# Graph attention layer with GCN mixing, output projection, residual and layer normalisation

A Trainium2 kernel in raw Bass, and a series of changes to it. Each change is traced through the code, then its result is given.

The kernel works through `GROUPS` groups of `PAIRS` row blocks of 128 tokens, with two buffer slots and the first and last two groups unrolled around a hardware loop. The sync engine loads, PE multiplies into eight PSUM banks, Scalar takes the high halves, exponentials and biases, Vector takes the masking, transposes, low halves and statistics, and Pool takes masks, bias sums and inverse deviations. Large products are split into F32R high and low parts and summed as three matmuls. Raw semaphores order the engines, many of them counted per group, so that a wait value names the group it stands for. A second path, taken when the largest adjacency value exceeds 1, redoes each row block with all edge types.

## The inputs

The reference program's inputs, by name, type and shape:

~~~text
x: float32 [128, 64, 384]
adj: int32 [128, 64, 64]
L0_gnn_dep_emb_table: float32 [45, 64]
L0_gnn_W1_w: float32 [448, 384]
L0_gnn_W1_b: float32 [384]
L0_gnn_W2_w: float32 [448, 384]
L0_gnn_W2_b: float32 [384]
L0_gnn_gcn_w: float32 [384, 384]
L0_gnn_gcn_b: float32 [384]
L0_gnn_Wo_w: float32 [384, 384]
L0_gnn_Wo_b: float32 [384]
~~~

## The kernel

This version passes the check below. Parts that the changes do not touch are left out, as marked.

~~~python
from contextlib import ExitStack
import concourse.bass as bass
from concourse import mybir
F32 = mybir.dt.float32
F32R = mybir.dt.float32r
I32 = mybir.dt.int32
ALU = mybir.AluOpType
ACT = mybir.ActivationFunctionType
AX_X = mybir.AxisListType.X
AX_XY = mybir.AxisListType.XY
P = 128
SQUARE = 32
NEG = 1.0e9
EPS = 1e-5
WARM_UP = 384, 384, 192
SHARE = 256
def gnn_layernorm_kernel(nc, x, x_t, adj, adj_t, edge, biases, w1_t, w2_t, gcn_w, wo_w, wo_b, out):
    HID, TOKENS = x_t.shape
    NODES = adj.shape[2]
    EDIM, NTYPES = edge.shape[0], edge.shape[1] - 2 * HID
    C = HID // P
    PAIRS = 4
    GT = PAIRS * P
    GROUPS = TOKENS // GT
    HALVES = PAIRS // 2
    MIX = PAIRS * NODES
    LAST = GROUPS - 1
# ... lines 28 to 37 left out
    with ExitStack() as ctx:
        def sb(name, shape, dt=F32):
            return ctx.enter_context(nc.sbuf_tensor(name, shape, dt))
        def sem(name):
            return ctx.enter_context(nc.semaphore(name))
# ... lines 43 to 94 left out
        veps = sb("veps", [P, 3 * PAIRS])
        mhalf = sb("mhalf", [P, 3 * PAIRS])
        eps_sb = sb("eps_sb", [P, 3 * PAIRS])
        rstd = sb("rstd", [P, 3 * PAIRS])
        nmr = sb("nmr", [P, 3 * PAIRS])
        nmean = sb("nmean", [P, 1])
        adj_max = sb("adj_max", [P, PAIRS, NODES], I32)
        row_max = sb("row_max", [P, 1])
        all_max = sb("all_max", [1, 1])
        general = sb("general", [1, 1], I32)
        kinds = sb("kinds", [P, NTYPES], I32)
        ones = sb("ones", [P, 1])
        zero = sb("zero", [P, 1])
        c1_all = sb("c1_all", [P, C, NTYPES])
        c2_all = sb("c2_all", [P, C, NTYPES])
        c12_all = sb("c12_all", [P, C, NTYPES])
        u_all = sb("u_all", [P, C, NTYPES])
        r_all = sb("r_all", [P, C, NTYPES])
        k_all = sb("k_all", [P, NTYPES])
        xu_sb = sb("xu_sb", [P, NTYPES])
        xr_sb = sb("xr_sb", [P, NTYPES])
        onehot = sb("onehot", [P, NODES, NTYPES])
        pick_u = sb("pick_u", [P, NODES])
        pick_r = sb("pick_r", [P, P])
        edges = sb("edges", [P, NODES])
        u_sb = sb("u_sb", [P, C])
        u_diag = onehot[:].rearrange("p m t -> p (m t)")[:, PAIRS * HID:(PAIRS + 1) * HID]
        products = onehot[:].rearrange("p m t -> p (m t)")[:, 0:PAIRS * HID].rearrange("p (q d) -> p q d", d=HID)
        banks = ctx.enter_context(nc.psum_tensor("banks", [P, 8, 512], F32))
        bank = [banks[:, i, :] for i in range(8)]
        score = bank[0]
        SCORE0_BANK = bank[0], bank[7]
        GEMM_BANK = [bank[2], bank[3], bank[1]]
        PROJ_BANK = bank[4:7]
        PROJ1_BANK = bank[1:4]
        M_BANK = bank[4:7]
        U_BANK = bank[7]
        C_BANK = bank[3]
        C_WIDTH = 32
        WARM_BANK = bank[3]
        MIX_BANK = ((4, 4, 6), (5, 5, 7))
        BLOCKS = 0, 2, 1
        K_AT = C * NODES
# ... lines 138 to 164 left out
        c_mm = sem("c_mm")
        ngb_ready = sem("ngb_ready")
        c12_sb_ready = sem("c12_sb_ready")
        c2_ready = sem("c2_ready")
        c1_ready = sem("c1_ready")
        xt0_hi = sem("xt0_hi")
        xt0_lo = sem("xt0_lo")
        m_mm = sem("m_mm")
        m_hi_ready = sem("m_hi_ready")
        m_lo_ready = sem("m_lo_ready")
        rk_mm = sem("rk_mm")
        rk_ready = sem("rk_ready")
        gcn_hi_ready = sem("gcn_hi_ready")
        gcn_lo_ready = sem("gcn_lo_ready")
        u_mm = sem("u_mm")
        u_ready = sem("u_ready")
        u_sb_ready = sem("u_sb_ready")
        u_diag_ready = sem("u_diag_ready")
        wo_hi_ready = sem("wo_hi_ready")
        wo_lo_ready = sem("wo_lo_ready")
        xhi = sem("xhi")
        xlo = sem("xlo")
        negm = sem("negm")
        xb = sem("xb")
# ... lines 189 to 213 left out
        veps_ready = sem("veps_ready")
        rstd_ready = sem("rstd_ready")
        y_ready = sem("y_ready")
        nmr_ready = sem("nmr_ready")
        y_end = sem("y_end")
        veps_end = sem("veps_end")
        nmean_ready = sem("nmean_ready")
        centred = sem("centred")
        tail_ready = sem("tail_ready")
        kinds_ready = sem("kinds_ready")
        zero_ready = sem("zero_ready")
        c_all_mm = sem("c_all_mm")
        c_all_ready = sem("c_all_ready")
# ... lines 227 to 251 left out
        def is_general(eng):
            eng.wait_ge(general_ready, 1)
            return eng.value_load(general[0:1, 0:1], min_val=0, max_val=1) > 0
        def f32(ap):
            return ap.bitcast(F32)
        def out_bank(g, q):
            if static(g, LAST - 2) and HALVES <= q:
                return bank[(3, 2)[q - HALVES]]
            if static(g, LAST - 1):
                return bank[(3, 1, 6, 7)[q]]
            if static(g, LAST):
                return bank[(3, 1, 2, 4)[q]]
            return bank[(1, 2, 3, 1)[q]]
        def gemm_bank(g):
            return [bank[2], bank[4], bank[5]] if static(g, LAST) else GEMM_BANK
        def column(g, q):
            return q + PAIRS * max(g - (LAST - 2), 0) if isinstance(g, int) else q
        def y_home(g, slot):
            if static(g, LAST):
                return xt_sb[:, 0].rearrange("p c t -> p (c t)").rearrange("p (q d) -> p q d", d=HID)
            return y_sb[:, slot]
        def hs_home(g):
            return (xt_hi[:, 0], xt_lo[:, 0]) if static(g, LAST - 1) else (hs_hi, hs_lo)
        def mixed(f):
            at, b0, b1 = MIX * (f % 2), MIX_BANK[0][f], MIX_BANK[1][f]
            halves = banks[:, b0:b1 + 1, at:at + MIX]
            return halves.rearrange("p h (q n) -> p h q n", n=NODES)
        def by_graph(row):
            return row.rearrange("p (q h n) -> p h q n", h=2, n=NODES)
        def run(eng, body):
            body(0, 0)
            body(1, 1)
            with eng.Fori(0, (GROUPS - 4) // 2) as i:
                body(2 * i + 2, 0)
                body(2 * i + 3, 1)
            body(LAST - 1, 0)
            body(LAST, 1)
        def static(g, n):
            return isinstance(g, int) and g == n
        def before(g, n):
            return not isinstance(g, int) or g < n
        def half(g, slot):
            return g // 2 if isinstance(g, int) else (g - slot) // 2
        STORES = [HALVES * (GROUPS // 2), HALVES * (GROUPS // 2 - 1) + PAIRS + 1]
        block = ctx.enter_context(nc.Block())
        @block.sync
        def _(sp):
            def load_adj(g, slot):
                for e in range(2):
                    sp.dma_start(adj_sb[e * NODES:(e + 1) * NODES, slot], adj_rows[g][e]).then_inc(adj_loaded[slot], 16)
# ... lines 302 to 305 left out
            for c in range(1, C):
                sp.dma_start(w2t_sb[:, c, 0:HID], w2_t[c * P:(c + 1) * P]).then_inc(w12_loaded[c], 16)
            sp.dma_start(xt_sb[:, 0, :, 0:GT // 2], xt_cols[0][:, :, 0:GT // 2]).then_inc(xt0_loaded, 16)
            sp.dma_start(xt_sb[:, 0, :, GT // 2:GT], xt_cols[0][:, :, GT // 2:GT]).then_inc(xt_loaded[0], 16)
            sp.dma_start(xt_sb[:, 1], xt_cols[1]).then_inc(xt_loaded[1], 16)
            sp.dma_start(x_sb[:, 0], x_rows[0]).then_inc(x_loaded[0], 16)
# ... lines 312 to 353 left out
            sp.wait_ge(y_ready, HALVES * (LAST - 2) + 1)
            sp.dma_start(out_rows[LAST][:, PAIRS - 1, 0:SHARE], y_home(LAST, 1)[:, PAIRS - 1, 0:SHARE]).then_inc(stored[1], 16)
            again = is_general(sp)
            for slot in range(2):
                sp.wait_ge(stored[slot], 1 + 16 * STORES[slot])
            with sp.If(again):
                sp.sem_inc(pair_stored, 1)
                with sp.Fori(0, TOKENS // P) as n:
                    sp.wait_ge(pair_stored, 1 + 16 * n)
                    sp.dma_start(xt_sb[:, 0, :, 0:P], xt_pair[n]).then_inc(pair_xt_loaded, 16)
                    sp.dma_start(x_sb[:, 0, 0, :], x_pair[n]).then_inc(pair_x_loaded, 16)
                    sp.dma_start(adj_sb[:, 0, 0, :], adj_pair[n]).then_inc(pair_adj_loaded, 16)
# ... lines 366 to 370 left out
        def _(pe):
            def three(acc, a_hi, a_lo, b_hi, b_lo, first, last):
                pe.matmul(acc, a_hi, b_hi, start=first, stop=False)
                pe.matmul(acc, a_hi, b_lo, start=False, stop=False)
                return pe.matmul(acc, a_lo, b_hi, start=False, stop=last)
            def proj(g, par, into=PROJ_BANK, parts=range(C * C)):
                for part in parts:
                    f, c = part // C, part % C
                    fs = slice(f * P, (f + 1) * P)
                    mm = three(into[f][:, 0:GT], m_hi[:, c, fs], m_lo[:, c, fs],
                               xt_hi[:, par, c, :], xt_lo[:, par, c, :], c == 0, c == C - 1)
                    if c == C - 1:
                        mm.then_inc(proj_mm, 1)
# ... lines 384 to 418 left out
                def pass_of(*streams):
                    for q in range(PAIRS):
                        for f, h in streams:
                            at = MIX * (f % 2)
                            rows = slice(h * NODES, (h + 1) * NODES)
                            for e in range(2):
                                mm = pe.matmul(
                                    bank[MIX_BANK[h][f]][e * NODES:(e + 1) * NODES, at + q * NODES:at + (q + 1) * NODES],
                                    x_sb[rows, par, q, f * P + e * NODES:f * P + (e + 1) * NODES],
                                    at_sb[rows, q * NODES:(q + 1) * NODES], start=True, stop=True)
                    return mm
# ... lines 430 to 432 left out
            def out(g, q):
# ... lines 434 to 437 left out
                elif q == PAIRS - 1 and static(g, LAST - 2):
                    pe.wait_ge(hslo, C * (g + 1) + 1)
                elif q == PAIRS - 1 and before(g, LAST - 2):
                    pe.wait_ge(added, PAIRS * g + 1)
                ts = slice(q * P, (q + 1) * P)
                high, low = hs_home(g)
                for n, c in enumerate(BLOCKS):
                    mm = three(out_bank(g, q)[:, 0:HID], high[:, c, ts], low[:, c, ts], wo_hi[:, c, :], wo_lo[:, c, :],
                               n == 0, n == C - 1)
                mm.then_inc(out_mm, 1)
            def warm(n):
                pe.matmul(WARM_BANK[:, 0:n], zero[:].to_broadcast([P, P]), zero[:].to_broadcast([P, n]),
                          start=True, stop=True)
            pe.wait_ge(warm_zero, 1)
            for n in WARM_UP:
                warm(n)
            def m_stage(c):
                pe.wait_ge(w12_loaded[c], 32)
                for d in range(C):
                    mm = pe.matmul(M_BANK[d][:, 0:HID + 1], w1t_sb[:, c, d * P:(d + 1) * P], w2t_sb[:, c, :],
                                   start=(c == 0), stop=(c == C - 1))
                    if c == C - 1:
                        mm.then_inc(m_mm, 1)
            def r_stage(d):
                for c in range(C):
                    for e in range(2):
                        at = d * P + e * NODES
                        pe.matmul(score[e * NODES:(e + 1) * NODES, d * NODES:(d + 1) * NODES],
                                  w2t_sb[:, c, at:at + NODES], c1_sb[:, c:c + 1].to_broadcast([P, NODES]),
                                  start=(c == 0), stop=(c == C - 1))
            pe.wait_ge(zero_column, 1)
            m_stage(0)
            for n in range(2):
                pe.wait_ge(edge_loaded[n], 16)
            pe.wait_ge(emb_ready, 1)
            pair = edge_pair[:].rearrange("p (n o) -> p n o", o=1).to_broadcast([2 * EDIM, 2, C_WIDTH])
            for c in range(C):
                mm = pe.matmul(C_BANK[:, 2 * c * C_WIDTH:2 * (c + 1) * C_WIDTH], edge_sb[:, NTYPES + c * P:NTYPES + (c + 1) * P],
                               pair, start=True, stop=True)
            mm.then_inc(c_mm, 1)
            pe.wait_ge(c2_ready, 2)
            for d in range(C):
                for e in range(2):
                    at = d * P + e * NODES
                    pe.matmul(M_BANK[d][e * NODES:(e + 1) * NODES, HID:HID + 1], w1t_sb[:, 0, at:at + NODES],
                              c2_sb[:, 0:1], start=False, stop=False)
            m_stage(1)
# ... lines 485 to 488 left out
            pe.wait_ge(c12_sb_ready, 1)
            pe.wait_ge(ones_ready, 1)
            pe.matmul(score[:, K_AT:K_AT + C], ones[:].to_broadcast([P, P]), c12_sb[:],
                      start=True, stop=True).then_inc(rk_mm, 1)
            pe.wait_ge(m_lo_ready, C)
            pe.wait_ge(u_sb_ready, 1)
            pe.wait_ge(xt0_lo, C)
            pe.wait_ge(xlo, 1)
            proj(0, 0, PROJ_BANK, range(C))
            pe.wait_ge(u_diag_ready, 1)
            pe.matmul(U_BANK[:, 0:HID], ones[:].to_broadcast([P, P]), u_diag, start=True, stop=True).then_inc(u_mm, 1)
            proj(0, 0, PROJ_BANK, range(C, C * C))
            pe.wait_ge(xlo, 2)
            proj(1, 1, PROJ1_BANK, range(2))
            def body(g, par):
                if not static(g, 0):
                    mix(g - 1, 1 - par)
# ... lines 506 to 530 left out
            pe.wait_ge(rowmax_ready, 1)
            pe.wait_ge(at_ready, GROUPS)
            pe.transpose(score[0:1, 0:P], row_max[:], ident[:]).then_inc(rowmax_mm, 1)
            with pe.If(is_general(pe)):
                for slot in range(2):
# ... lines 536 to 553 left out
                with pe.Fori(0, TOKENS // P) as n:
# ... lines 555 to 570 left out
                    pe.wait_ge(pair_pick, 6 * n + 3)
                    pe.matmul(score[:, 0:P], pick_r[:], ident[:], start=False, stop=True).then_inc(pair_score_mm, 1)
                    pe.wait_ge(pair_attn, n + 1)
                    pe.transpose(score[:, P:2 * P], attn[:, 0, :], ident[:]).then_inc(pair_turn_mm, 1)
                    pe.wait_ge(pair_at_ready, n + 1)
                    for f in range(C):
# ... lines 577 to 585 left out
        def _(act):
# ... lines 587 to 591 left out
            def split_x(g, slot):
                act.wait_ge(xt_loaded[slot], 16 * (half(g, slot) + 1))
                act.copy(xt_hi[:, slot], xt_sb[:, slot]).then_inc(xhi, 1)
            def project_out(g, of=PROJ_BANK, parts=range(C)):
                for f in parts:
                    act.wait_ge(proj_mm, C * g + f + 1)
                    act.activation(gt_sb[:, f, :], of[f][:, 0:GT], ACT.Identity,
                                   bias=r_sb[:, f:f + 1]).then_inc(gt_ready, 1)
            def row_terms(g):
                act.wait_ge(xu_ready, g + 1)
                act.activation(srow[:], xu_row[:], ACT.Identity, bias=k_sb[:, 0:1]).then_inc(srow_ready, 1)
            def normalise_last(g, slot, n, pairs):
                act.wait_ge(nmr_ready, n)
                for q in pairs:
                    at = column(g, q)
                    a = act.activation(y_home(g, slot)[:, q, :], y_home(g, slot)[:, q, :], ACT.Identity,
                                       bias=nmr[:, at:at + 1], scale=rstd[:, at:at + 1])
                a.then_inc(y_end, 1)
            act.wait_ge(xt0_loaded, 16)
            for c in range(C):
                act.copy(xt_hi[:, 0, c, 0:GT // 2], xt_sb[:, 0, c, 0:GT // 2]).then_inc(xt0_hi, 1)
            act.wait_ge(xt_loaded[0], 16)
            act.copy(xt_hi[:, 0, :, GT // 2:GT], xt_sb[:, 0, :, GT // 2:GT]).then_inc(xhi, 1)
            for d in range(C):
                act.wait_ge(m_mm, d + 1)
                act.copy(m_hi[:, d, :], M_BANK[d][:, 0:HID]).then_inc(m_hi_ready, 1)
            split_x(1, 1)
            act.wait_ge(gcn_loaded, 16)
            act.copy(gcn_hi[:], gcn_sb[:]).then_inc(gcn_hi_ready, 1)
            act.wait_ge(rk_ready, 2)
            project_out(0)
            row_terms(0)
            act.wait_ge(wo_loaded, 16)
            act.copy(wo_hi[:], wo_sb[:]).then_inc(wo_hi_ready, 1)
            def weigh(g):
                if static(g, 0):
                    act.wait_ge(masked_half, 3)
                else:
                    act.wait_ge(masked, 3 * (g + 1))
                for q in range(PAIRS):
                    if static(g, 0) and q == HALVES:
                        act.wait_ge(masked, 3)
                    a = act.activation(prob[:, q, :], rel[:, q, :], ACT.Exp, bias=nmax[:, q:q + 1],
                                       accum_out=psum_row[:, q:q + 1])
                a.then_inc(expd, 1)
            def split_z(g):
                act.wait_ge(mix_part, g + 1)
                for n, f in enumerate(BLOCKS):
                    if n == 1:
                        act.wait_ge(mix_mm, g + 1)
                    elif n == C - 1:
                        act.wait_ge(zlo, C * g + 1)
                    act.copy(by_graph(z_hi[:, f, :]), mixed(f)).then_inc(zhi, 1)
            def hidden(g):
                if static(g, 0):
                    act.wait_ge(ngb_ready, 1)
                else:
                    act.wait_ge(hslo, C * g)
                for f in range(C):
                    act.wait_ge(gemm_mm, C * g + f + 1)
                    act.activation(hs_home(g)[0][:, f, :], gemm_bank(g)[f][:, 0:GT], ACT.Relu,
                                   bias=gb_sb[:, f:f + 1]).then_inc(hshi, 1)
                    act.wait_ge(hshi, C * g + f + 1)
                    act.activation(less_sb[:, f, :], f32(hs_home(g)[0][:, f, :]), ACT.Identity,
                                   bias=ngb_sb[:, f:f + 1]).then_inc(less_ready, 1)
            def body(g, par):
                if static(g, 0):
# ... lines 659 to 668 left out
                    split_x(g + 2, par)
                if before(g, LAST):
                    project_out(g + 1)
                    row_terms(g + 1)
                else:
                    split_z(g)
                    normalise_last(LAST - 2, 1, 1, (0, 1))
                    normalise_last(LAST - 2, 1, 1, (2, 3))
                    hidden(g)
            run(act, body)
            normalise_last(LAST - 1, 0, 2, (0, 1))
            normalise_last(LAST - 1, 0, 3, (2, 3))
            for q in range(PAIRS - 1):
                normalise_last(LAST, 1, q + 4, (q,))
            end, at = y_home(LAST, 1)[:, PAIRS - 1, SHARE:HID], column(LAST, PAIRS - 1)
            act.wait_ge(nmean_ready, 1)
            act.activation(end, end, ACT.Identity, bias=nmean[:, 0:1]).then_inc(centred, 1)
            act.wait_ge(rstd_ready, LAST + 5)
            act.wait_ge(centred, 1)
            act.activation(end, end, ACT.Identity, bias=zero[:, 0:1], scale=rstd[:, at:at + 1]).then_inc(tail_ready, 1)
            act.wait_ge(tail_ready, 1)
            act.dma_start(out_rows[LAST][:, PAIRS - 1, SHARE:HID], end).then_inc(stored[1], 16)
            with act.If(is_general(act)):
                with act.Fori(0, TOKENS // P) as n:
# ... lines 693 to 695 left out
                    act.wait_ge(pair_turn_mm, n + 1)
                    act.copy(at_sb[:, 0:P], score[:, P:2 * P]).then_inc(pair_at_ready, 1)
                    act.wait_ge(pair_mix_mm, n + 1)
                    for f in range(C):
# ... lines 700 to 703 left out
        def _(dve):
            def row_products(g, slot):
                dve.wait_ge(x_loaded[slot], 16 * (half(g, slot) + 1))
                if not static(g, 0):
                    dve.wait_ge(srow_ready, g)
                for q in range(PAIRS):
                    a = dve.scalar_tensor_tensor(products[:, q, :], x_sb[:, slot, q, :], 1.0, u_row[:], ALU.mult, ALU.mult,
                                                 accum_out=xu_row[:, q:q + 1])
                a.then_inc(xu_ready, 1)
            def add_x(g, slot, q):
                if q == 0:
                    dve.wait_ge(xb, g + 1)
                dve.wait_ge(out_mm, PAIRS * g + q + 1)
                dve.tensor_tensor(y_home(g, slot)[:, q, :], out_bank(g, q)[:, 0:HID], y_home(g, slot)[:, q, :],
                                  ALU.add).then_inc(added, 1)
            def statistics(g, slot, q):
                dve.wait_ge(added, PAIRS * g + q + 1)
                dve.bn_stats(stats[:, q, :], y_home(g, slot)[:, q, :]).then_inc(statd, 1)
            def residual(g, slot, q):
                add_x(g, slot, q)
                statistics(g, slot, q)
            def moments(g, pairs):
                for q in pairs:
                    a = dve.bn_aggr(mv[:, column(g, q), :], stats[:, q, :])
                a.then_inc(aggrd, 1)
            def normalise(g, slot, n, pairs):
                dve.wait_ge(rstd_ready, n)
                for q in pairs:
                    at = column(g, q)
                    a = dve.tensor_scalar(y_home(g, slot)[:, q, :], y_home(g, slot)[:, q, :], mv[:, at, 0:1], rstd[:, at:at + 1],
                                          ALU.subtract, ALU.mult)
                a.then_inc(y_ready, 1)
            dve.memset(zero[:], 0.0).then_inc(warm_zero, 1)
            dve.memset(w2t_sb[:, 0, HID:HID + 1], 0.0).then_inc(zero_column, 1)
            dve.memset(attn[:], 0.0).then_inc(attn_zero, 1)
            dve.memset(ones[:], 1.0).then_inc(ones_ready, 1)
            dve.memset(adj_max[:], 0).then_inc(max_zero, 1)
            dve.memset(edge_pair[:], 0.0).then_inc(pair_zero, 1)
            dve.wait_ge(pair_zero, 1)
            dve.wait_ge(edge_loaded[0], 16)
            dve.tensor_copy(edge_pair[0:EDIM, 0:1], emb1_sb[:, 1:2])
            dve.tensor_copy(edge_pair[EDIM:2 * EDIM, 1:2], emb1_sb[:, 1:2]).then_inc(emb_ready, 1)
            dve.tensor_copy(emb2_sb, emb1_sb)
            dve.wait_ge(bias_loaded, 16)
            dve.tensor_scalar(ngb_sb[:], gb_sb, -1.0, None, ALU.mult).then_inc(ngb_ready, 1)
            dve.wait_ge(c_mm, 1)
            dve.tensor_tensor(w2t_sb[:, 1:C, HID], C_BANK[:, 3 * C_WIDTH:2 * C * C_WIDTH:2 * C_WIDTH], b2_sb[:, 1:C],
# ... lines 751 to 754 left out
            dve.wait_ge(c1_ready, 1)
            dve.tensor_tensor(c12_sb[:], c1_sb[:], c2_sb[:], ALU.mult).then_inc(c12_sb_ready, 1)
            for c in range(C):
                dve.wait_ge(xt0_hi, c + 1)
                dve.tensor_tensor(xt_lo[:, 0, c, 0:GT // 2], xt_sb[:, 0, c, 0:GT // 2],
                                  f32(xt_hi[:, 0, c, 0:GT // 2]), ALU.subtract).then_inc(xt0_lo, 1)
            for d in range(C):
                dve.wait_ge(m_hi_ready, d + 1)
                dve.tensor_tensor(m_lo[:, d, :], M_BANK[d][:, 0:HID], f32(m_hi[:, d, :]),
                                  ALU.subtract).then_inc(m_lo_ready, 1)
            dve.tensor_copy(u_sb[:], banks[:, 4:7, HID]).then_inc(u_sb_ready, 1)
            dve.wait_ge(ident_ready, 1)
            dve.wait_ge(u_sb_ready, 1)
            for d in range(C):
                a = dve.tensor_scalar(u_diag[:, d * P:(d + 1) * P], ident[:], u_sb[:, d:d + 1], None, ALU.mult)
            a.then_inc(u_diag_ready, 1)
            dve.wait_ge(rk_mm, 1)
            dve.tensor_copy(r_sb[:], score[:, 0:K_AT:NODES]).then_inc(rk_ready, 1)
            dve.tensor_reduce(k_sb[:], score[:, K_AT:K_AT + C], AX_X, ALU.add).then_inc(rk_ready, 1)
            dve.wait_ge(u_mm, 1)
            dve.tensor_copy(u_row[:], U_BANK[:, 0:HID]).then_inc(u_ready, 1)
            dve.wait_ge(u_ready, 1)
            row_products(0, 0)
            dve.wait_ge(gcn_hi_ready, 1)
            dve.tensor_tensor(gcn_lo[:], gcn_sb[:], f32(gcn_hi[:]), ALU.subtract).then_inc(gcn_lo_ready, 1)
            def most(slot):
                dve.tensor_tensor(adj_max[:], adj_max[:], adj_sb[:, slot], ALU.max).then_inc(adjmax, 1)
            def low_z(g):
                for n, f in enumerate(BLOCKS):
                    dve.wait_ge(zhi, C * g + n + 1)
                    for h in range(HALVES):
                        a = dve.tensor_tensor(by_graph(z_lo[:, f, :])[:, h], mixed(f)[:, h],
                                              by_graph(f32(z_hi[:, f, :]))[:, h], ALU.subtract)
                    a.then_inc(zlo, 1)
            def low_hidden(g, f):
                dve.wait_ge(less_ready, C * g + f + 1)
                dve.scalar_tensor_tensor(hs_home(g)[1][:, f, :], gemm_bank(g)[f][:, 0:GT], ngb_sb[:, f:f + 1],
                                         less_sb[:, f, :], ALU.max, ALU.subtract).then_inc(hslo, 1)
            def turn(g):
                dve.wait_ge(normed, 2 * (g + 1))
                dve.transpose(at_sb[:], weights[:].rearrange("p q n -> p (q n)")).then_inc(turned, 1)
                if static(g, LAST):
                    low_hidden(g - 1, 0)
                dve.wait_ge(turned, g + 1)
                crossed = at_sb[:].rearrange("p (q n) -> p q n", n=NODES)
                for to, of in ((1, 0), (0, 1), (3, 2), (2, 3)):
                    i, j = of % 2 * SQUARE, to % 2 * SQUARE
                    a = dve.transpose(crossed[to * SQUARE:(to + 1) * SQUARE, :, i:i + SQUARE],
                                      weights[of * SQUARE:(of + 1) * SQUARE, :, j:j + SQUARE])
                a.then_inc(at_ready, 1)
            def mask_scores(pairs, into, slot, done, count):
                qs = slice(pairs.start, pairs.stop)
                for q in pairs:
                    a = dve.scalar_tensor_tensor(rel[:, q, :], into[:, q * NODES:(q + 1) * NODES],
                                                 srow[:, q:q + 1], adj_sb[:, slot, q, :], ALU.add, ALU.mult)
                a.then_inc(done, 1)
                dve.wait_ge(done, count + 1)
                dve.tensor_tensor(rel[:, qs], rel[:, qs], neg_sb[:, slot, qs], ALU.add).then_inc(done, 1)
                dve.wait_ge(done, count + 2)
                dve.tensor_reduce(nmax[:, qs], rel[:, qs], AX_X, ALU.max, negate=True).then_inc(done, 1)
            def body(g, par):
                if not static(g, 0):
# ... lines 817 to 826 left out
                if not (static(g, 0) or static(g, 1) or static(g, LAST)):
                    dve.wait_ge(statd, PAIRS * (g - 1))
                if static(g, 0):
                    dve.wait_ge(max_zero, 1)
# ... lines 831 to 838 left out
                dve.tensor_tensor(weights[:], prob[:], rsum[:].rearrange("p (q o) -> p q o", o=1)
                                  .to_broadcast([P, PAIRS, NODES]), ALU.mult).then_inc(normed, 1)
                turn(g)
                if static(g, 1):
# ... lines 843 to 857 left out
                residual(g - 2, par, 3)
                dve.wait_ge(statd, PAIRS * (g - 1))
                moments(g - 2, range(PAIRS))
                low_z(g)
                residual(g - 1, 1 - par, 0)
                residual(g - 1, 1 - par, 1)
                dve.wait_ge(statd, PAIRS * (g - 1) + 2)
                moments(g - 1, (0, 1))
                dve.wait_ge(adjmax, GROUPS)
                dve.tensor_reduce(row_max[:], adj_max[:], AX_XY, ALU.max).then_inc(rowmax_ready, 1)
                for f in range(C):
                    low_hidden(g, f)
                residual(g - 1, 1 - par, 2)
                residual(g - 1, 1 - par, 3)
                dve.wait_ge(statd, PAIRS * g)
                moments(g - 1, (2, 3))
            run(dve, body)
            for q in range(PAIRS):
                residual(LAST, 1, q)
                dve.wait_ge(statd, PAIRS * LAST + q + 1)
                moments(LAST, (q,))
            end, at = y_home(LAST, 1)[:, PAIRS - 1, :], column(LAST, PAIRS - 1)
            dve.wait_ge(aggrd, LAST + 5)
            dve.tensor_scalar(veps[:, at:at + 1], mv[:, at, 1:2], EPS, None, ALU.add).then_inc(veps_end, 1)
            dve.tensor_scalar(nmean[:], mv[:, at, 0:1], -1.0, None, ALU.mult).then_inc(nmean_ready, 1)
            dve.wait_ge(rowmax_mm, 1)
            dve.tensor_reduce(all_max[:], score[0:1, 0:P], AX_X, ALU.max).then_inc(allmax_ready, 1)
            dve.wait_ge(allmax_ready, 1)
            dve.tensor_scalar(general[:], all_max[:], 1.0, None, ALU.is_gt).then_inc(general_ready, 1)
            dve.wait_ge(rstd_ready, LAST + 5)
            dve.tensor_scalar(end[:, 0:SHARE], end[:, 0:SHARE], mv[:, at, 0:1], rstd[:, at:at + 1],
                              ALU.subtract, ALU.mult).then_inc(y_ready, 1)
            with dve.If(is_general(dve)):
                dve.memset(ones[:], 1.0)
                dve.memset(pick_r[:], 0.0).then_inc(zero_ready, 1)
                dve.wait_ge(c_all_mm, 1)
                for n, (c_all, b_sb) in enumerate(((c1_all, b1_sb), (c2_all, b2_sb))):
# ... lines 895 to 898 left out
                dve.wait_ge(c_all_ready, 1)
                dve.tensor_tensor(c12_all[:], c1_all[:], c2_all[:], ALU.mult).then_inc(c12_ready, 1)
                dve.wait_ge(tables_mm, 1)
                for c in range(C):
# ... lines 903 to 908 left out
                def spread(row):
                    return row.rearrange("p (o t) -> p o t", o=1).to_broadcast([P, NODES, NTYPES])
                with dve.Fori(0, TOKENS // P) as n:
# ... lines 912 to 918 left out
                    for side, row in ((1, xr_sb), (0, xu_sb)):
# ... lines 920 to 926 left out
                        dve.wait_ge(pair_pick, done + 1)
                        dve.tensor_tensor(onehot[:], onehot[:], spread(row[:]), ALU.mult).then_inc(pair_pick, 1)
                        dve.wait_ge(pair_pick, done + 2)
                        if side:
# ... lines 931 to 941 left out
                    a.then_inc(pair_rel, 1)
                    dve.tensor_scalar(edges[:], adj_sb[:, 0, 0, :], 0, None, ALU.not_equal).then_inc(pair_rel, 1)
                    dve.wait_ge(pair_rel, 5 * n + 2)
                    dve.tensor_scalar(neg_sb[:, 0, 0, :], edges[:], NEG, -NEG, ALU.mult, ALU.add)
                    dve.tensor_tensor(rel[:, 0, :], rel[:, 0, :], edges[:], ALU.mult).then_inc(pair_rel, 1)
                    dve.wait_ge(pair_rel, 5 * n + 3)
                    dve.tensor_tensor(rel[:, 0, :], rel[:, 0, :], neg_sb[:, 0, 0, :], ALU.add).then_inc(pair_rel, 1)
                    dve.wait_ge(pair_rel, 5 * n + 4)
                    dve.tensor_reduce(nmax[:, 0:1], rel[:, 0, :], AX_X, ALU.max, negate=True).then_inc(pair_rel, 1)
                    dve.wait_ge(pair_exp, n + 1)
                    dve.reciprocal(rsum[:, 0:1], psum_row[:, 0:1]).then_inc(pair_rsum, 1)
# ... lines 953 to 964 left out
                    dve.wait_ge(pair_y, 3 * n + 2)
                    dve.bn_stats(stats[:, 0, :], y_sb[:, 0, 0, :]).then_inc(pair_y, 1)
                    dve.wait_ge(pair_y, 3 * (n + 1))
                    dve.tensor_copy(stats[:, 1, :], stats[:, 0, :])
                    dve.bn_aggr(mv[:, 0, :], stats[:, 0, :]).then_inc(pair_aggr, 1)
                    dve.wait_ge(pair_rstd, n + 1)
                    dve.tensor_scalar(y_sb[:, 0, 0, :], y_sb[:, 0, 0, :], mv[:, 0, 0:1], rstd[:, 0:1],
                                      ALU.subtract, ALU.mult).then_inc(pair_y_ready, 1)
        @block.gpsimd
        def _(pool):
            def split_x(g, slot):
                pool.wait_ge(xhi, g + 1)
                pool.tensor_tensor(xt_lo[:, slot], xt_sb[:, slot], f32(xt_hi[:, slot]),
                                   ALU.subtract).then_inc(xlo, 1)
            def mask(g, slot):
                pool.tensor_scalar(neg_sb[:, slot], adj_sb[:, slot], NEG, -NEG, ALU.mult, ALU.add).then_inc(negm, 1)
            def bias_x(g, slot):
                if static(g, LAST):
                    pool.wait_ge(y_last_loaded, 16)
                else:
                    pool.wait_ge(y_loaded[slot], 16 * (half(g, slot) + 1))
                pool.tensor_tensor(y_home(g, slot), y_home(g, slot),
                                   wob_sb[:].rearrange("p (o n) -> p o n", o=1).to_broadcast([P, PAIRS, HID]),
                                   ALU.add).then_inc(xb, 1)
            def inverse_std(n, g, qs):
                qs = slice(column(g, qs.start), column(g, qs.start) + qs.stop - qs.start)
                pool.wait_ge(aggrd, n)
                pool.tensor_tensor(veps[:, qs], mv[:, qs, 1], eps_sb[:, qs], ALU.add).then_inc(veps_ready, 1)
                pool.wait_ge(veps_ready, n)
                pool.tensor_tensor(rstd[:, qs], veps[:, qs], mhalf[:, qs], ALU.pow).then_inc(rstd_ready, 1)
            def shift(n, g, pairs):
                pool.wait_ge(rstd_ready, n)
                for q in pairs:
                    at = column(g, q)
                    a = pool.tensor_scalar(nmr[:, at:at + 1], mv[:, at, 0:1], rstd[:, at:at + 1], -1.0, ALU.mult, ALU.mult)
                a.then_inc(nmr_ready, 1)
            pool.memset(mhalf[:], -0.5)
            pool.memset(eps_sb[:], EPS)
            pool.iota(kinds[:], pattern=[[1, NTYPES]], base=0, channel_multiplier=0).then_inc(kinds_ready, 1)
            pool.memset(ident[:], 0.0).then_inc(ident_zero, 1)
            pool.wait_ge(ident_zero, 1)
            pool.affine_select(out=ident[:], in_=ident[:], compare_op=ALU.not_equal, fill=1.0, base=0,
                               pattern=[[-1, P]], channel_multiplier=1).then_inc(ident_ready, 1)
            pool.wait_ge(xhi, 1)
            pool.tensor_tensor(xt_lo[:, 0, :, GT // 2:GT], xt_sb[:, 0, :, GT // 2:GT],
                               f32(xt_hi[:, 0, :, GT // 2:GT]), ALU.subtract).then_inc(xlo, 1)
            split_x(1, 1)
            pool.wait_ge(adj_loaded[0], 32)
            mask(0, 0)
            pool.wait_ge(wob_loaded, 16)
            def body(g, par):
# ... lines 1016 to 1020 left out
                if static(g, 1):
                    pool.wait_ge(wo_hi_ready, 1)
                    pool.tensor_tensor(wo_lo[:], wo_sb[:], f32(wo_hi[:]), ALU.subtract).then_inc(wo_lo_ready, 1)
                    pool.wait_ge(xu_ready, g + 2)
                elif not (static(g, 0) or static(g, LAST)):
                    pool.wait_ge(y_ready, HALVES * (g - 1))
                if not static(g, 0):
                    bias_x(g - 1, 1 - par)
                if static(g, LAST):
                    bias_x(g, par)
                    inverse_std(g - 1, g - 2, slice(0, PAIRS))
                    shift(g - 1, g - 2, range(PAIRS))
                    for h in range(HALVES):
                        inverse_std(g + h, g - 1, slice(2 * h, 2 * h + 2))
                        shift(g + h, g - 1, (2 * h, 2 * h + 1))
                    return
                mask(g + 1, 1 - par)
                if before(g, LAST - 1):
                    split_x(g + 2, par)
            run(pool, body)
            for q in range(PAIRS - 1):
                inverse_std(LAST + 2 + q, LAST, slice(q, q + 1))
                shift(LAST + 2 + q, LAST, (q,))
            end = slice(column(LAST, PAIRS - 1), column(LAST, PAIRS - 1) + 1)
            pool.wait_ge(veps_end, 1)
            pool.tensor_tensor(rstd[:, end], veps[:, end], mhalf[:, end], ALU.pow).then_inc(rstd_ready, 1)
            with pool.If(is_general(pool)):
                with pool.Fori(0, TOKENS // P) as n:
                    pool.wait_ge(pair_aggr, n + 1)
                    pool.tensor_tensor(veps[:, 0:1], mv[:, 0, 1:2], eps_sb[:, 0:1], ALU.add).then_inc(pair_veps, 1)
                    pool.wait_ge(pair_veps, n + 1)
                    pool.tensor_tensor(rstd[:, 0:1], veps[:, 0:1], mhalf[:, 0:1], ALU.pow).then_inc(pair_rstd, 1)
def kernel(x, adj, L0_gnn_dep_emb_table, L0_gnn_W1_w, L0_gnn_W1_b, L0_gnn_W2_w, L0_gnn_W2_b,
           L0_gnn_gcn_w, L0_gnn_gcn_b, L0_gnn_Wo_w, L0_gnn_Wo_b):
# ... lines 1055 to 1060 left out
    def columns(b):
        return np.asarray(b).reshape(-1, P).T
# ... lines 1063 to 1077 left out
    for name, a in laid_out.items():
        a = np.ascontiguousarray(a)
        arrays[f"in_{name}_dram"] = a
        args.append(nc.dram_tensor(f"in_{name}_dram", a.shape, mybir.dt.from_np(a.dtype), kind="ExternalInput").ap())
    out = nc.dram_tensor("out_0_dram", x.shape, F32, kind="ExternalOutput").ap()
# ... lines 1083 to 1086 left out
~~~

## The check

Each version is built for the chip and then run in the instruction-level simulator with its race detector on. The run must end, and the outputs must be finite and agree with the reference within bounds. A version can fail by a data race (a PSUM bank conflict among them), a semaphore race, a deadlock, NaN or inf, wrong values, a read of memory that it has not written, or a refusal by the build. The simulator fills memory that was never written with NaN and refuses most reads of bytes that still belong to an earlier tile.

## Change 1, to the kernel above

~~~diff
--- before.py
+++ after.py
@@ -104,6 +104,7 @@
         general = sb("general", [1, 1], I32)
         kinds = sb("kinds", [P, NTYPES], I32)
         ones = sb("ones", [P, 1])
+        ones_r = sb("ones_r", [P, 1], F32R)
         zero = sb("zero", [P, 1])
         c1_all = sb("c1_all", [P, C, NTYPES])
         c2_all = sb("c2_all", [P, C, NTYPES])
@@ -118,7 +119,8 @@
         pick_r = sb("pick_r", [P, P])
         edges = sb("edges", [P, NODES])
         u_sb = sb("u_sb", [P, C])
-        u_diag = onehot[:].rearrange("p m t -> p (m t)")[:, PAIRS * HID:(PAIRS + 1) * HID]
+        u_hi = sb("u_hi", [P, HID], F32R)
+        u_lo = sb("u_lo", [P, HID], F32R)
         products = onehot[:].rearrange("p m t -> p (m t)")[:, 0:PAIRS * HID].rearrange("p (q d) -> p q d", d=HID)
         banks = ctx.enter_context(nc.psum_tensor("banks", [P, 8, 512], F32))
         bank = [banks[:, i, :] for i in range(8)]
@@ -179,6 +181,7 @@
         u_mm = sem("u_mm")
         u_ready = sem("u_ready")
         u_sb_ready = sem("u_sb_ready")
+        u_hi_ready = sem("u_hi_ready")
         u_diag_ready = sem("u_diag_ready")
         wo_hi_ready = sem("wo_hi_ready")
         wo_lo_ready = sem("wo_lo_ready")
@@ -451,9 +454,9 @@
             pe.wait_ge(warm_zero, 1)
             for n in WARM_UP:
                 warm(n)
-            def m_stage(c):
+            def m_stage(c, blocks=range(C)):
                 pe.wait_ge(w12_loaded[c], 32)
-                for d in range(C):
+                for d in blocks:
                     mm = pe.matmul(M_BANK[d][:, 0:HID + 1], w1t_sb[:, c, d * P:(d + 1) * P], w2t_sb[:, c, :],
                                    start=(c == 0), stop=(c == C - 1))
                     if c == C - 1:
@@ -466,7 +469,7 @@
                                   w2t_sb[:, c, at:at + NODES], c1_sb[:, c:c + 1].to_broadcast([P, NODES]),
                                   start=(c == 0), stop=(c == C - 1))
             pe.wait_ge(zero_column, 1)
-            m_stage(0)
+            m_stage(0, range(C - 1))
             for n in range(2):
                 pe.wait_ge(edge_loaded[n], 16)
             pe.wait_ge(emb_ready, 1)
@@ -475,6 +478,7 @@
                 mm = pe.matmul(C_BANK[:, 2 * c * C_WIDTH:2 * (c + 1) * C_WIDTH], edge_sb[:, NTYPES + c * P:NTYPES + (c + 1) * P],
                                pair, start=True, stop=True)
             mm.then_inc(c_mm, 1)
+            m_stage(0, range(C - 1, C))
             pe.wait_ge(c2_ready, 2)
             for d in range(C):
                 for e in range(2):
@@ -496,7 +500,8 @@
             pe.wait_ge(xlo, 1)
             proj(0, 0, PROJ_BANK, range(C))
             pe.wait_ge(u_diag_ready, 1)
-            pe.matmul(U_BANK[:, 0:HID], ones[:].to_broadcast([P, P]), u_diag, start=True, stop=True).then_inc(u_mm, 1)
+            pe.matmul(U_BANK[:, 0:HID], ones_r[:].to_broadcast([P, P]), u_hi[:], start=True, stop=False)
+            pe.matmul(U_BANK[:, 0:HID], ones_r[:].to_broadcast([P, P]), u_lo[:], start=False, stop=True).then_inc(u_mm, 1)
             proj(0, 0, PROJ_BANK, range(C, C * C))
             pe.wait_ge(xlo, 2)
             proj(1, 1, PROJ1_BANK, range(2))
@@ -737,6 +742,7 @@
             dve.memset(w2t_sb[:, 0, HID:HID + 1], 0.0).then_inc(zero_column, 1)
             dve.memset(attn[:], 0.0).then_inc(attn_zero, 1)
             dve.memset(ones[:], 1.0).then_inc(ones_ready, 1)
+            dve.wait_ge(ones_ready, 1)
             dve.memset(adj_max[:], 0).then_inc(max_zero, 1)
             dve.memset(edge_pair[:], 0.0).then_inc(pair_zero, 1)
             dve.wait_ge(pair_zero, 1)
@@ -765,8 +771,14 @@
             dve.tensor_copy(u_sb[:], banks[:, 4:7, HID]).then_inc(u_sb_ready, 1)
             dve.wait_ge(ident_ready, 1)
             dve.wait_ge(u_sb_ready, 1)
+            dve.tensor_copy(ones_r[:], ones[:])
             for d in range(C):
-                a = dve.tensor_scalar(u_diag[:, d * P:(d + 1) * P], ident[:], u_sb[:, d:d + 1], None, ALU.mult)
+                a = dve.tensor_scalar(u_hi[:, d * P:(d + 1) * P], ident[:], u_sb[:, d:d + 1], None, ALU.mult)
+            a.then_inc(u_hi_ready, 1)
+            dve.wait_ge(u_hi_ready, 1)
+            for d in range(C):
+                a = dve.scalar_tensor_tensor(u_lo[:, d * P:(d + 1) * P], ident[:], u_sb[:, d:d + 1],
+                                             f32(u_hi[:, d * P:(d + 1) * P]), ALU.mult, ALU.subtract)
             a.then_inc(u_diag_ready, 1)
             dve.wait_ge(rk_mm, 1)
             dve.tensor_copy(r_sb[:], score[:, 0:K_AT:NODES]).then_inc(rk_ready, 1)
~~~

The sum that fills `u_row` becomes two F32R matmuls over `u_hi` and the remainder `u_lo`, replacing `u_diag`, and the last block of `m_stage(0)` moves behind the `C_BANK` matmuls. Two things are to be checked: whether `ones_r`, `u_hi` and `u_lo` are all complete once `u_diag_ready` lets PE read them, and whether `M_BANK[C - 1]` is still started before anything accumulates into it.

The increment of `u_diag_ready` rides on the last of three `u_lo` instructions, behind the `ones_r` copy and three `u_hi` writes. The Trainium skill's page "PSUM — Partial Sum Buffer" calls Vector's queue strict FIFO, so that increment closes all seven. A Vector read of a fresh Vector result needs a semaphore, by the page "VectorE: DVE Perf Modes": `ones_ready` at 1 stands between memset and copy, `u_hi_ready` at 1 between `u_hi` and its subtraction. All three operands are complete when PE passes, and only the second matmul signals `u_mm`.

`m_stage(0, range(C - 1))` starts banks 4 and 5, the `C_BANK` matmuls write bank 3, and `m_stage(0, range(C - 1, C))` starts bank 6, all ahead of `pe.wait_ge(c2_ready, 2)` and the `start=False` matmuls. PE's writes land in issue order, so bank 6 is started first. `c_mm` now frees Vector while that block reads `w2t_sb[:, 0, :]`, yet Vector's write goes to `w2t_sb[:, 1:C, HID]` and its PSUM read is in bank 3. Both places hold.

Verdict: it passes the check.

Result: the version passed the check.

## Change 2, on top of change 1

~~~diff
--- before.py
+++ after.py
@@ -170,6 +170,7 @@
         c2_ready = sem("c2_ready")
         c1_ready = sem("c1_ready")
         xt0_hi = sem("xt0_hi")
+        xt0_half = sem("xt0_half")
         xt0_lo = sem("xt0_lo")
         m_mm = sem("m_mm")
         m_hi_ready = sem("m_hi_ready")
@@ -615,8 +616,6 @@
             act.wait_ge(xt0_loaded, 16)
             for c in range(C):
                 act.copy(xt_hi[:, 0, c, 0:GT // 2], xt_sb[:, 0, c, 0:GT // 2]).then_inc(xt0_hi, 1)
-            act.wait_ge(xt_loaded[0], 16)
-            act.copy(xt_hi[:, 0, :, GT // 2:GT], xt_sb[:, 0, :, GT // 2:GT]).then_inc(xhi, 1)
             for d in range(C):
                 act.wait_ge(m_mm, d + 1)
                 act.copy(m_hi[:, d, :], M_BANK[d][:, 0:HID]).then_inc(m_hi_ready, 1)
@@ -764,6 +763,8 @@
                 dve.wait_ge(xt0_hi, c + 1)
                 dve.tensor_tensor(xt_lo[:, 0, c, 0:GT // 2], xt_sb[:, 0, c, 0:GT // 2],
                                   f32(xt_hi[:, 0, c, 0:GT // 2]), ALU.subtract).then_inc(xt0_lo, 1)
+            dve.wait_ge(xt_loaded[0], 16)
+            dve.tensor_copy(xt_hi[:, 0, :, GT // 2:GT], xt_sb[:, 0, :, GT // 2:GT]).then_inc(xhi, 1)
             for d in range(C):
                 dve.wait_ge(m_hi_ready, d + 1)
                 dve.tensor_tensor(m_lo[:, d, :], M_BANK[d][:, 0:HID], f32(m_hi[:, d, :]),
~~~

The copy of the second half of group 0 into `xt_hi` moves from the Scalar engine to the Vector engine and still increments `xhi`. Two things are to be checked: whether `xhi` at 1 can only mean that this half is written, given the increment in `split_x(1, 1)`, and whether PE reads that half in `proj(0, 0)` only after the Vector copy.

Two engines now increment `xhi`: Vector on its copy of `xt_hi[:, 0, :, GT // 2:GT]`, and Scalar in `split_x(1, 1)`. Ahead of its increment Scalar waits for `m_mm` up to 3 and for `xt_loaded[1]`; Vector's copy waits for `xt_loaded[0]`, a separate transfer. Pool's `pool.wait_ge(xhi, 1)` passes on whichever increment comes first.

Pool's next signal behind that wait is `xlo`, and PE awaits `xlo` only after `pe.wait_ge(m_lo_ready, C)`, which itself follows `m_hi_ready` and `m_mm`. Scalar's increment therefore hangs on nothing that Pool does after its wait. Scalar can raise `xhi` to 1 for group 1 ahead of Vector's copy, and Pool subtracts a half that is not written. The value 1 names no writer, which is a semaphore race.

PE's own read of the half is ordered: the three `m_lo_ready` increments stand behind Vector's copy in a strict FIFO queue. Its `xt_lo` operand, however, comes from Pool's unguarded subtraction, so wrong values can reach `proj(0, 0)`.

Verdict: it fails with a semaphore race.

Result: the version failed with a semaphore race.

~~~text
SemaphoreRace: Activation (I-1590) increments semaphore 157:xhi from 1 to 2 and is not ordered after Pool (I-2627)'s wait for it >= 1, which can be met by DVE (I-1941) (incremented it to 1) and also by this update: on hardware the wait may pass after either.
~~~

## Change 3, on top of change 1

~~~diff
--- before.py
+++ after.py
@@ -170,6 +170,7 @@
         c2_ready = sem("c2_ready")
         c1_ready = sem("c1_ready")
         xt0_hi = sem("xt0_hi")
+        xt0_half = sem("xt0_half")
         xt0_lo = sem("xt0_lo")
         m_mm = sem("m_mm")
         m_hi_ready = sem("m_hi_ready")
@@ -615,8 +616,6 @@
             act.wait_ge(xt0_loaded, 16)
             for c in range(C):
                 act.copy(xt_hi[:, 0, c, 0:GT // 2], xt_sb[:, 0, c, 0:GT // 2]).then_inc(xt0_hi, 1)
-            act.wait_ge(xt_loaded[0], 16)
-            act.copy(xt_hi[:, 0, :, GT // 2:GT], xt_sb[:, 0, :, GT // 2:GT]).then_inc(xhi, 1)
             for d in range(C):
                 act.wait_ge(m_mm, d + 1)
                 act.copy(m_hi[:, d, :], M_BANK[d][:, 0:HID]).then_inc(m_hi_ready, 1)
@@ -764,6 +763,8 @@
                 dve.wait_ge(xt0_hi, c + 1)
                 dve.tensor_tensor(xt_lo[:, 0, c, 0:GT // 2], xt_sb[:, 0, c, 0:GT // 2],
                                   f32(xt_hi[:, 0, c, 0:GT // 2]), ALU.subtract).then_inc(xt0_lo, 1)
+            dve.wait_ge(xt_loaded[0], 16)
+            dve.tensor_copy(xt_hi[:, 0, :, GT // 2:GT], xt_sb[:, 0, :, GT // 2:GT]).then_inc(xt0_half, 1)
             for d in range(C):
                 dve.wait_ge(m_hi_ready, d + 1)
                 dve.tensor_tensor(m_lo[:, d, :], M_BANK[d][:, 0:HID], f32(m_hi[:, d, :]),
@@ -985,7 +986,7 @@
         @block.gpsimd
         def _(pool):
             def split_x(g, slot):
-                pool.wait_ge(xhi, g + 1)
+                pool.wait_ge(xhi, g)
                 pool.tensor_tensor(xt_lo[:, slot], xt_sb[:, slot], f32(xt_hi[:, slot]),
                                    ALU.subtract).then_inc(xlo, 1)
             def mask(g, slot):
@@ -1017,7 +1018,7 @@
             pool.wait_ge(ident_zero, 1)
             pool.affine_select(out=ident[:], in_=ident[:], compare_op=ALU.not_equal, fill=1.0, base=0,
                                pattern=[[-1, P]], channel_multiplier=1).then_inc(ident_ready, 1)
-            pool.wait_ge(xhi, 1)
+            pool.wait_ge(xt0_half, 1)
             pool.tensor_tensor(xt_lo[:, 0, :, GT // 2:GT], xt_sb[:, 0, :, GT // 2:GT],
                                f32(xt_hi[:, 0, :, GT // 2:GT]), ALU.subtract).then_inc(xlo, 1)
             split_x(1, 1)
~~~

The copy of the second half of group 0 into `xt_hi` moves to the Vector engine under a new semaphore `xt0_half`, and Pool's `split_x` waits for one `xhi` fewer. Two things are to be checked: whether `xhi` at `g` means that group `g` of `xt_hi` is written, and whether `xt0_half`, through `xlo`, orders every reader of the moved half behind its copy.

Scalar's `split_x` makes the increments of `xhi`: first `split_x(1, 1)`, then the calls from `body`, in group order. The semaphore reads 1 after group 1 and 2 after group 2. Pool's `pool.wait_ge(xhi, g)` asks for 1 before it subtracts group 1 and for 2 before group 2. Group 0 is no longer in the count, one engine raises it, and each value names one group.

Vector's copy waits for `xt_loaded[0]` at 16 and raises `xt0_half` once. Pool waits for that 1, subtracts with `f32(xt_hi[:, 0, :, GT // 2:GT])`, and raises `xlo` to 1. PE takes `pe.wait_ge(xlo, 1)` before `proj(0, 0, PROJ_BANK, range(C))`, so its matmuls follow Pool's read, which follows the copy. `split_x(1, 1)` still brings `xlo` to 2 for `proj(1, 1)`. The slot's next writer is Scalar's `split_x(2, 0)`, behind `project_out(0)` and its waits for `proj_mm` at 1, 2 and 3, hence behind those matmuls. Every reader is covered on both sides.

Verdict: it passes the check.

Result: the version passed the check.

## Change 4, to the kernel above

~~~diff
--- before.py
+++ after.py
@@ -98,6 +98,9 @@
         rstd = sb("rstd", [P, 3 * PAIRS])
         nmr = sb("nmr", [P, 3 * PAIRS])
         nmean = sb("nmean", [P, 1])
+        ident_r = sb("ident_r", [P, P], F32R)
+        end_hi = sb("end_hi", [P, HID], F32R)
+        end_lo = sb("end_lo", [P, HID], F32R)
         adj_max = sb("adj_max", [P, PAIRS, NODES], I32)
         row_max = sb("row_max", [P, 1])
         all_max = sb("all_max", [1, 1])
@@ -217,6 +220,9 @@
         nmr_ready = sem("nmr_ready")
         y_end = sem("y_end")
         veps_end = sem("veps_end")
+        ident_r_ready = sem("ident_r_ready")
+        end_hi_ready = sem("end_hi_ready")
+        end_lo_ready = sem("end_lo_ready")
         nmean_ready = sem("nmean_ready")
         centred = sem("centred")
         tail_ready = sem("tail_ready")
@@ -441,9 +447,15 @@
                     pe.wait_ge(added, PAIRS * g + 1)
                 ts = slice(q * P, (q + 1) * P)
                 high, low = hs_home(g)
+                end = static(g, LAST) and q == PAIRS - 1
+                if end:
+                    pe.wait_ge(ident_r_ready, 1)
+                    pe.wait_ge(end_lo_ready, 1)
+                    pe.matmul(out_bank(g, q)[:, 0:HID], ident_r[:], end_hi[:], start=True, stop=False)
+                    pe.matmul(out_bank(g, q)[:, 0:HID], ident_r[:], end_lo[:], start=False, stop=False)
                 for n, c in enumerate(BLOCKS):
                     mm = three(out_bank(g, q)[:, 0:HID], high[:, c, ts], low[:, c, ts], wo_hi[:, c, :], wo_lo[:, c, :],
-                               n == 0, n == C - 1)
+                               n == 0 and not end, n == C - 1)
                 mm.then_inc(out_mm, 1)
             def warm(n):
                 pe.matmul(WARM_BANK[:, 0:n], zero[:].to_broadcast([P, P]), zero[:].to_broadcast([P, n]),
@@ -672,6 +684,8 @@
                     row_terms(g + 1)
                 else:
                     split_z(g)
+                    act.wait_ge(xb, GROUPS)
+                    act.copy(end_hi[:], y_home(g, par)[:, PAIRS - 1, :]).then_inc(end_hi_ready, 1)
                     normalise_last(LAST - 2, 1, 1, (0, 1))
                     normalise_last(LAST - 2, 1, 1, (2, 3))
                     hidden(g)
@@ -682,7 +696,7 @@
                 normalise_last(LAST, 1, q + 4, (q,))
             end, at = y_home(LAST, 1)[:, PAIRS - 1, SHARE:HID], column(LAST, PAIRS - 1)
             act.wait_ge(nmean_ready, 1)
-            act.activation(end, end, ACT.Identity, bias=nmean[:, 0:1]).then_inc(centred, 1)
+            act.activation(end, out_bank(LAST, PAIRS - 1)[:, SHARE:HID], ACT.Identity, bias=nmean[:, 0:1]).then_inc(centred, 1)
             act.wait_ge(rstd_ready, LAST + 5)
             act.wait_ge(centred, 1)
             act.activation(end, end, ACT.Identity, bias=zero[:, 0:1], scale=rstd[:, at:at + 1]).then_inc(tail_ready, 1)
@@ -775,6 +789,7 @@
             dve.tensor_copy(u_row[:], U_BANK[:, 0:HID]).then_inc(u_ready, 1)
             dve.wait_ge(u_ready, 1)
             row_products(0, 0)
+            dve.tensor_copy(ident_r[:], ident[:]).then_inc(ident_r_ready, 1)
             dve.wait_ge(gcn_hi_ready, 1)
             dve.tensor_tensor(gcn_lo[:], gcn_sb[:], f32(gcn_hi[:]), ALU.subtract).then_inc(gcn_lo_ready, 1)
             def most(slot):
@@ -872,10 +887,15 @@
                 dve.wait_ge(statd, PAIRS * g)
                 moments(g - 1, (2, 3))
             run(dve, body)
-            for q in range(PAIRS):
+            for q in range(PAIRS - 1):
                 residual(LAST, 1, q)
                 dve.wait_ge(statd, PAIRS * LAST + q + 1)
                 moments(LAST, (q,))
+            total = out_bank(LAST, PAIRS - 1)[:, 0:HID]
+            dve.wait_ge(out_mm, PAIRS * GROUPS)
+            dve.bn_stats(stats[:, PAIRS - 1, :], total).then_inc(statd, 1)
+            dve.wait_ge(statd, PAIRS * GROUPS)
+            moments(LAST, (PAIRS - 1,))
             end, at = y_home(LAST, 1)[:, PAIRS - 1, :], column(LAST, PAIRS - 1)
             dve.wait_ge(aggrd, LAST + 5)
             dve.tensor_scalar(veps[:, at:at + 1], mv[:, at, 1:2], EPS, None, ALU.add).then_inc(veps_end, 1)
@@ -884,8 +904,9 @@
             dve.tensor_reduce(all_max[:], score[0:1, 0:P], AX_X, ALU.max).then_inc(allmax_ready, 1)
             dve.wait_ge(allmax_ready, 1)
             dve.tensor_scalar(general[:], all_max[:], 1.0, None, ALU.is_gt).then_inc(general_ready, 1)
+            dve.wait_ge(centred, 1)
             dve.wait_ge(rstd_ready, LAST + 5)
-            dve.tensor_scalar(end[:, 0:SHARE], end[:, 0:SHARE], mv[:, at, 0:1], rstd[:, at:at + 1],
+            dve.tensor_scalar(end[:, 0:SHARE], total[:, 0:SHARE], mv[:, at, 0:1], rstd[:, at:at + 1],
                               ALU.subtract, ALU.mult).then_inc(y_ready, 1)
             with dve.If(is_general(dve)):
                 dve.memset(ones[:], 1.0)
@@ -1033,6 +1054,10 @@
                     for h in range(HALVES):
                         inverse_std(g + h, g - 1, slice(2 * h, 2 * h + 2))
                         shift(g + h, g - 1, (2 * h, 2 * h + 1))
+                        if h == 0:
+                            pool.wait_ge(end_hi_ready, 1)
+                            pool.tensor_tensor(end_lo[:], y_home(g, par)[:, PAIRS - 1, :], f32(end_hi[:]),
+                                               ALU.subtract).then_inc(end_lo_ready, 1)
                     return
                 mask(g + 1, 1 - par)
                 if before(g, LAST - 1):
~~~

The last residual is added on PE by two `ident_r` matmuls over `end_hi` and `end_lo`, and its statistics and normalisation read PSUM directly. Two things are to be checked: whether the waits through `end_hi_ready` and `end_lo_ready` form no cycle with the work ahead of them, and whether accesses to `out_bank(LAST, PAIRS - 1)` by PE, Scalar and Vector are ordered against one another.

`xb` reaches `GROUPS` when `bias_x(g, par)` ends in Pool's last body, ahead of Pool's new wait. Scalar's `end_hi` copy needs that and `split_z(g)`, whose `zlo` Vector gives before its residuals of group `LAST - 1`; `normalise_last` comes after the copy. Before its wait for `end_hi_ready`, Pool needs `aggrd` at `LAST`, which rests on the first two `out_mm` counts of group `LAST - 1`. Only `out(LAST, PAIRS - 1)`, the last count of all, waits for `end_lo_ready`. No work ahead of a wait depends on it.

The bank is 4, and the Trainium skill's page "PSUM — Partial Sum Buffer" forbids two engines in one bank and quadrant at once, reads included. The `ident_r` matmuls stand where the first matmul into that bank stood before, behind the same waits and two more, and `n == 0 and not end` lets the rest accumulate. Vector's `bn_stats` waits for `out_mm` at `PAIRS * GROUPS`; `statd`, `aggrd` and `nmean_ready` put Scalar's read behind it; Vector's second read of `total` waits for `centred`. The accesses follow one chain.

Verdict: it passes the check.

Result: the version passed the check.

## Change 5, on top of change 4

~~~diff
--- before.py
+++ after.py
@@ -1049,15 +1049,13 @@
                     bias_x(g - 1, 1 - par)
                 if static(g, LAST):
                     bias_x(g, par)
+                    pool.wait_ge(end_hi_ready, 1)
+                    pool.tensor_tensor(end_lo[:], y_home(g, par)[:, PAIRS - 1, :], f32(end_hi[:]), ALU.subtract).then_inc(end_lo_ready, 1)
                     inverse_std(g - 1, g - 2, slice(0, PAIRS))
                     shift(g - 1, g - 2, range(PAIRS))
                     for h in range(HALVES):
                         inverse_std(g + h, g - 1, slice(2 * h, 2 * h + 2))
                         shift(g + h, g - 1, (2 * h, 2 * h + 1))
-                        if h == 0:
-                            pool.wait_ge(end_hi_ready, 1)
-                            pool.tensor_tensor(end_lo[:], y_home(g, par)[:, PAIRS - 1, :], f32(end_hi[:]),
-                                               ALU.subtract).then_inc(end_lo_ready, 1)
                     return
                 mask(g + 1, 1 - par)
                 if before(g, LAST - 1):
~~~

Pool's computation of `end_lo`, with its wait on `end_hi_ready`, moves ahead of the `inverse_std` and `shift` calls for groups `LAST - 2` and `LAST - 1`. Two things are to be checked: whether the Scalar engine can reach the `end_hi` copy without any `rstd_ready` or `nmr_ready` that Pool now issues later, and whether `end_lo` reads `y_home(g, par)` only after `bias_x(g, par)` has finished.

At Pool's earlier wait, `nmr_ready` is 0 and `rstd_ready` covers groups up to `LAST - 3`. Scalar's first taker of `nmr_ready`, `normalise_last(LAST - 2, 1, 1, (0, 1))`, stands after the `end_hi` copy. Ahead of the copy stands `split_z(g)`, which waits for `mix_part`, `mix_mm` and `zlo`, the last from Vector's `low_z(g)`. Vector takes `rstd_ready` in `normalise`, but those calls are over: Pool's `body(LAST - 1, 0)` already waited for `y_ready` at `HALVES * (LAST - 2)`, and the one further count the sync engine awaits comes from Vector's closing `tensor_scalar`. Scalar reaches the copy without Pool's later results.

Bodies 1 to `LAST` each call `bias_x(g - 1, 1 - par)`, which makes `LAST` increments of `xb`, and `bias_x(g, par)` makes `GROUPS`. Scalar copies only after `act.wait_ge(xb, GROUPS)`, and Pool subtracts only after that copy's `end_hi_ready`. Both inputs of `end_lo` are therefore finished. `end_lo_ready` still gets one increment for PE's wait at 1, so the data and the count agree.

Verdict: it passes the check.

Result: the version passed the check.

## Change 6, on top of change 3

~~~diff
--- before.py
+++ after.py
@@ -986,7 +986,7 @@
         @block.gpsimd
         def _(pool):
             def split_x(g, slot):
-                pool.wait_ge(xhi, g)
+                pool.wait_ge(xhi, g + 1)
                 pool.tensor_tensor(xt_lo[:, slot], xt_sb[:, slot], f32(xt_hi[:, slot]),
                                    ALU.subtract).then_inc(xlo, 1)
             def mask(g, slot):
~~~

Pool's `split_x` waits for `xhi` at `g + 1` instead of `g`, while the second half of group 0 still signals `xt0_half`. Two things are to be checked: whether the increments left on `xhi` reach `g + 1` for every group that `split_x` handles, and whether the Scalar engine can issue each awaited increment without needing the `xlo` that the waiting `split_x` would give.

Scalar raises `xhi` in `split_x(1, 1)` and then in the calls of `split_x` from `body`, once per group from group 1 on, while group 0 signals `xt0_half`. After group `g` the value is `g`. Pool's `split_x` asks for `g + 1`: 2 for group 1, and `GROUPS` for group `LAST`, although only `LAST` increments exist. That shortfall at the end is a second fault; the call for group 1 is met first.

For `xhi` at 2 Scalar must reach `split_x(2, 0)` in `body(1, 1)`. `weigh(0)` stands ahead of it, in `body(0, 0)`, at `act.wait_ge(masked_half, 3)`. Those counts come from Vector's `mask_scores` on group 0's scores, which PE makes in its `body(0, 0)`. PE is held before it at `pe.wait_ge(xlo, 2)`: `xlo` is 1 from the half-group subtraction, and its second increment belongs to Pool's `split_x(1, 1)`, which waits for `xhi` at 2. Pool, Scalar, Vector and PE close the circle and the run cannot end.

Verdict: it deadlocks.

Result: the version deadlocked.

~~~text
DeadlockException: Deadlock detected!
simulate(): machine quiescent with 54 timeline(s) still parked — deadlock:
  core 0 I-1605: parked on DeviceAcquire { device: Engine { engine: Activation, component: WAIT_STAGE }, role: OTHER, parts: DeviceParts { mask: 65535, mode: 0 } }
  core 0 I-1605: parked on SemWait { wait: SyncWait { sync_type: semaphore, id: 169, ant_name: Some("masked_half"), wait_mode: sem_ge_imm, wait_value: Some(3), wait_reg: None }, receive_overhead_ns: 8 }
  core 0 I-1606: parked on DeviceAcquire { device: Engine { engine: Activation, component: WAIT_STAGE }, role: OTHER, parts: DeviceParts { mask: 65535, mode: 0 } }
  core 0 I-1608: parked on DeviceAcquire { device: Engine { engine: Activation, component: WAIT_STAGE }, role: OTHER, parts: DeviceParts { mask: 65535, mode: 0 } }
[cut]
~~~
